# A change to a kernel

A Trainium2 kernel in Tile for eight cores. Each change is traced through the code before it is run; then its result is given, and at the end why.

## The inputs

From the reference program:

~~~python
kernel_name = 'mk_adj_resnorm_d2_adj_r2_ea862b'
~~~

The reference program's inputs, by name, type and shape, before any split over the cores:

~~~text
x: bfloat16 [4096, 256]
adj: bfloat16 [4096, 4096]
L0_gnn_W1: bfloat16 [256, 256]
L0_gnn_b1: bfloat16 [256]
L0_gnn_asrc1: bfloat16 [256]
L0_gnn_adst1: bfloat16 [256]
L0_gnn_W2: bfloat16 [256, 256]
L0_gnn_b2: bfloat16 [256]
L0_gnn_asrc2: bfloat16 [256]
L0_gnn_adst2: bfloat16 [256]
L1_gnn_wq0: bfloat16 [256, 256]
L1_gnn_bq0: bfloat16 [256]
L1_gnn_wk0: bfloat16 [256, 256]
L1_gnn_bk0: bfloat16 [256]
L1_gnn_wv0: bfloat16 [256, 256]
L1_gnn_bv0: bfloat16 [256]
L1_gnn_wres: bfloat16 [256, 256]
L1_gnn_bres: bfloat16 [256]
L1_gnn_wq1: bfloat16 [256, 256]
L1_gnn_bq1: bfloat16 [256]
L1_gnn_wk1: bfloat16 [256, 256]
L1_gnn_bk1: bfloat16 [256]
L1_gnn_wv1: bfloat16 [256, 256]
L1_gnn_bv1: bfloat16 [256]
~~~

## The kernel

This version passes the check below.

~~~python
from contextlib import ExitStack
import concourse.bass as bass
import concourse.tile as tile
from concourse import mybir
BF = mybir.dt.bfloat16
F32 = mybir.dt.float32
ALU = mybir.AluOpType
ACTF = mybir.ActivationFunctionType
AX = mybir.AxisListType
GROUPS = [list(range(8))]
SAFE = 30.0
LATE1, LATE2 = 24, 20
XW = 272
def input_shard_spec():
    return {"adj": (("core_a", "core_b", "hbm"), None)}
def kernel(tc, ins, outs):
    with ExitStack() as es:
        _body(tc, tc.nc, ins, outs[0], es)
def _weave(fg, bg, per):
    bg = iter(bg)
    for _ in fg:
        for _ in range(per):
            f = next(bg, None)
            if f is not None:
                f()
    for f in bg:
        f()
def _body(tc, nc, ins, out, es):
    V, S, G, T = nc.vector, nc.scalar, nc.gpsimd, nc.tensor
    keep = es.enter_context(tc.sbuf_pool(name="keep", bufs=1))
    work = es.enter_context(tc.sbuf_pool(name="work", bufs=2))
    ps_big = es.enter_context(tc.psum_pool(name="ps_big", bufs=4))
    ps_tp = es.enter_context(tc.psum_pool(name="ps_tp", bufs=2))
    ps_mi = es.enter_context(tc.psum_pool(name="ps_mi", bufs=2))
    def K(shape, dt, name):
        return keep.tile(shape, dt, name=name)
    def tp_tile():
        return ps_tp.tile([128, 1024], BF, name="tp")
    def mi_tile():
        return ps_mi.tile([128, 512], F32, name="mi")
    def big_tile():
        return ps_big.tile([128, 512], F32, name="big")
    adjT = K([128, 4, 8, 512], BF, "adjT")
    h1a = [K([128, 8, XW], BF, f"h1a{r}") for r in range(4)]
    ident = K([128, 128], BF, "ident")
    ones = K([128, 128], BF, "ones")
    xown = K([128, 4, 256], BF, "xown")
    h0s = K([128, 4, XW], BF, "h0s")
    x1f = K([128, 4, 256], F32, "x1f")
    h1s = K([128, 4, XW], BF, "h1s")
    x1Ts = K([128, 4, 2, 128], BF, "x1Ts")
    epsc = K([128, 4], F32, "epsc")
    V.memset(epsc[:], -0.5)
    eps5 = K([128, 1], F32, "eps5")
    V.memset(eps5[:], 1e-5)
    eroot = K([128, 1], F32, "eroot")
    pid = nc.sync.partition_id()
    G.memset(ident[:], 0.0)
    G.affine_select(out=ident[:], in_=ident[:], compare_op=ALU.not_equal, fill=1.0, base=0,
                    pattern=[[-1, 128]], channel_multiplier=1)
    G.memset(ones[:], 1.0)
    g_mask = ExitStack()
    gat = g_mask.enter_context(tc.sbuf_pool(name="gat", bufs=1))
    g_x = ExitStack()
    gx = g_x.enter_context(tc.sbuf_pool(name="gx", bufs=1))
    g_st = ExitStack()
    wst = es.enter_context(tc.sbuf_pool(name="wst", bufs=1, side="right"))
    early = g_st.enter_context(tc.sbuf_pool(name="early", bufs=1, side="right"))
    stage = g_st.enter_context(tc.sbuf_pool(name="stage", bufs=4, side="right"))
    defer1 = g_st.enter_context(tc.sbuf_pool(name="defer1", bufs=10, side="right"))
    mask = gat.tile([128, 4, 8, 512], BF, name="mask")
    h0a = [gx.tile([128, 8, XW], BF, name=f"h0a{r}") for r in range(4)]
    def load_bc(name):
        t = early.tile([128, 256], BF, name="bc_" + name)
        nc.sync.dma_start(out=t[:], in_=ins[name][:].partition_broadcast(128))
        return t
    def load_wx(name):
        t = early.tile([128, 2, 258], BF, name="wx_" + name)
        nc.sync.dma_start(out=t[:, :, 0:256], in_=ins[name].rearrange("(c p) d -> p c d", p=128))
        return t
    nc.sync.dma_start(out=xown[:], in_=ins["x"][bass.ds(pid * 512, 512), :].rearrange("(r p) d -> p r d", p=128))
    W1 = load_wx("L0_gnn_W1")
    a1s, a1d, b1b = load_bc("L0_gnn_asrc1"), load_bc("L0_gnn_adst1"), load_bc("L0_gnn_b1")
    stages = []
    def load_adj(R, after=None):
        st = stage.tile([128, 4, 512], BF, name="st")
        d = nc.sync.dma_start(out=st[:],
                              in_=ins["adj"].rearrange("(r p) j -> p r j", p=128)[:, :, R * 512:(R + 1) * 512])
        if after is not None:
            tc.add_manual_dep(d.ins, after.ins.name,
                              mybir.DependencyInfo(mybir.DependencyClass.Sync, mybir.DependencyReason.DATA),
                              reason="the row exchange goes first on the DMA rings")
        stages.append(st)
    load_adj(0)
    adiag = early.tile([128, 4, 128], BF, name="adiag")
    load_adj(1)
    W2 = load_wx("L0_gnn_W2")
    a2s, a2d = load_bc("L0_gnn_asrc2"), load_bc("L0_gnn_adst2")
    b2s = []
    def load_rest(after):
        for R in range(2, 8):
            load_adj(R, after if R == 2 else None)
        for r in range(4):
            nc.sync.dma_start(out=adiag[:, r, :],
                              in_=ins["adj"][r * 128:(r + 1) * 128, bass.ds(pid * 512 + r * 128, 128)])
        b2s.append(load_bc("L0_gnn_b2"))
    wq = [wst.tile([128, 2, 256], BF, name=f"w_wq{i}") for i in range(2)]
    wk = [wst.tile([128, 2, 256], BF, name=f"w_wk{i}") for i in range(2)]
    wv = [wst.tile([128, 2, 256], BF, name=f"w_wv{i}") for i in range(2)]
    wres = wst.tile([128, 2, 256], BF, name="w_wres")
    bqc = [K([128, 2], BF, f"c_bq{i}") for i in range(2)]
    brow = K([128, 3, 256], BF, "brow")
    G.memset(brow[:], 0.0)
    def load_attention_weights():
        for i in range(2):
            for t, w in ((wq, "wq"), (wk, "wk"), (wv, "wv")):
                nc.sync.dma_start(out=t[i][:], in_=ins[f"L1_gnn_{w}{i}"].rearrange("(c p) d -> p c d", p=128))
            nc.sync.dma_start(out=bqc[i][:], in_=ins[f"L1_gnn_bq{i}"].rearrange("(c p) -> p c", p=128),
                              allow_slow_non_contiguous=True)
        nc.sync.dma_start(out=wres[:], in_=ins["L1_gnn_wres"].rearrange("(c p) d -> p c d", p=128))
        for k, name in enumerate(("L1_gnn_bv0", "L1_gnn_bres", "L1_gnn_bv1")):
            nc.sync.dma_start(out=brow[0:1, k, :], in_=ins[name][:].unsqueeze(0))
    def score_vectors(Wm, a_s, a_d, tag):
        wc = K([128, 2, 2], F32, "wc" + tag)
        for c in range(2):
            for k, a in enumerate((a_s, a_d)):
                junk = work.tile([128, 256], F32, name="y4", bufs=5)
                V.scalar_tensor_tensor(out=junk[:], in0=Wm[:, c, 0:256], scalar=1.0, in1=a[:], op0=ALU.mult,
                                       op1=ALU.mult, accum_out=wc[:, c, k:k + 1])
        lo = K([128, 2, 2], BF, "wlo" + tag)
        V.tensor_copy(out=Wm[:, :, 256:258], in_=wc[:])
        V.tensor_tensor(out=lo[:], in0=wc[:], in1=Wm[:, :, 256:258], op=ALU.subtract)
        return lo
    def score_rows(Wm, lo, tag):
        wh = K([128, 2, 2], F32, "wh" + tag)
        wl = K([128, 2, 2], F32, "wl" + tag)
        V.tensor_copy(out=wh[:], in_=Wm[:, :, 256:258])
        V.tensor_copy(out=wl[:], in_=lo[:])
        rep = K([128, 2, 2, 128], BF, "wrep" + tag)
        for k in range(2):
            for c in range(2):
                S.activation(out=rep[:, k, c, :], in_=ones[:], func=ACTF.Copy, scale=(wh if k == 0 else wl)[:, c, 1:2])
        return rep
    def linear(Wm, lo, bb, xT, hs):
        ps = mi_tile()
        for c in range(2):
            T.matmul(ps[:, 0:258], xT[:, c, :], Wm[:, c, :], start=(c == 0), stop=False)
        for c in range(2):
            T.matmul(ps[:, 256:258], xT[:, c, :], lo[:, c, :], start=False, stop=(c == 1))
        V.tensor_tensor(out=hs[:, 0:256], in0=ps[:, 0:256], in1=bb[:], op=ALU.add)
        return V.tensor_copy(out=scores_of(hs), in_=ps[:, 256:258])
    def scores_of(rows):
        return rows[..., 258:262].bitcast(F32)
    def tpose(src):
        tp = tp_tile()
        for c in range(2):
            T.transpose(tp[:, c * 128:(c + 1) * 128], src[:, c * 128:(c + 1) * 128], ident[:])
        return tp[:, 0:256].rearrange("p (c r) -> p c r", c=2)
    def ecopy(eng, out, in_):
        if eng is S:
            S.copy(out=out, in_=in_)
        else:
            eng.tensor_copy(out=out, in_=in_)
    def gather(cc, sem, dst, src):
        i32 = mybir.dt.int32
        inc = cc.remote_dma_broadcast_einops(dst.bitcast(i32), src.bitcast(i32), remote_sem=sem,
                                             repeat="R p f -> S p R f")
        cc.wait_inc(sem, inc, acquire=[dst])
    def flatT(t):
        return t.rearrange("p c i -> p (c i)")
    cc_stack = ExitStack()
    cc = cc_stack.enter_context(tc.collective(
        replica_groups=GROUPS, sems=8, shared_outs=[t[:] for t in h0a + h1a]))
    sems = list(cc.sems)
    def gat_g_tiles(tag):
        return gat.tile([128, 512], BF, name="G" + tag), gat.tile([128, 512], F32, name="sdb" + tag)
    def gat_g(tiles, xT4, rep, a=0, b=4):
        Gt, sdb = tiles
        ps = mi_tile()
        q = slice(a * 128, b * 128)
        n = 0
        for c in range(2):
            for k in range(2):
                T.matmul(ps[:, q], rep[:, k, c, :], xT4[:, a:b, c, :], start=(n == 0), stop=(n == 3))
                n += 1
        S.activation(out=Gt[:, q], in_=ps[:, q], func=ACTF.Exp, scale=0.8)
        return lambda: S.copy(out=sdb[:, q], in_=ps[:, q])
    def adj_block(b, eng=S):
        R, rr = b // 2, b % 2
        tp = tp_tile().rearrange("p (a i) -> p a i", a=2)
        for k in range(2):
            r = rr * 2 + k
            for rt in range(4):
                T.transpose(tp[:, k, rt * 128:(rt + 1) * 128], stages[R][:, rt, r * 128:(r + 1) * 128], ident[:])
        ecopy(eng, adjT[:, rr * 2:rr * 2 + 2, R, :], tp)
    def mask_block(b):
        R, rr = b // 2, b % 2
        V.tensor_scalar(out=mask[:, rr * 2:rr * 2 + 2, R, :], in0=adjT[:, rr * 2:rr * 2 + 2, R, :], scalar1=0.0,
                        scalar2=None, op0=ALU.not_equal)
    g_order = ExitStack()
    g_order.enter_context(tc.manual_schedule())
    G.memset(h0s[:, :, 256:XW], 1.0)
    xoT = early.tile([128, 4, 2, 128], BF, name="xoT")
    for r in range(4):
        ecopy(S, xoT[:, r], tpose(xown[:, r, :]))
    lo1 = score_vectors(W1, a1s, a1d, "1")
    rep1 = score_rows(W1, lo1, "1")
    for r in range(4):
        last = linear(W1, lo1, b1b, xoT[:, r], h0s[:, r, :])
        gather(cc, sems[r], h0a[r][:], h0s[:, r, :])
    load_rest(last)
    load_attention_weights()
    G1, sdb1 = gat_g_tiles("1")
    adj_block(0)
    gat_g((G1, sdb1), xoT, rep1)
    lo2 = score_vectors(W2, a2s, a2d, "2")
    adj0 = K([128, 4], F32, "adj0")
    def own_diagonal():
        for r in range(4):
            junk = work.tile([128, 256], F32, name="y4", bufs=5)
            V.scalar_tensor_tensor(out=junk[:, 0:128], in0=adiag[:, r, :], scalar=1.0, in1=ident[:], op0=ALU.mult,
                                   op1=ALU.mult, accum_out=adj0[:, r:r + 1])
        V.tensor_scalar(out=adj0[:], in0=adj0[:], scalar1=0.0, scalar2=None, op0=ALU.is_equal)
    def gat_diag(sc, tag):
        ug = K([128, 3, 4], F32, "ug" + tag)
        Dg = gat.tile([128, 4, 128], BF, name="Dg" + tag)
        S.activation(out=ug[:, 0, :], in_=sc[:, :, 0], func=ACTF.Exp)
        S.activation(out=ug[:, 1, :], in_=sc[:, :, 0], func=ACTF.Exp, scale=0.2)
        S.activation(out=ug[:, 2, :], in_=sc[:, :, 1], func=ACTF.Exp, scale=0.8)
        yield Dg
        V.tensor_tensor(out=ug[:, 0, :], in0=ug[:, 0, :], in1=ug[:, 2, :], op=ALU.mult)
        V.tensor_tensor(out=ug[:, 0, :], in0=ug[:, 0, :], in1=ug[:, 1, :], op=ALU.max)
        V.tensor_tensor(out=ug[:, 0, :], in0=ug[:, 0, :], in1=adj0[:], op=ALU.mult)
        yield
        for r in range(4):
            S.activation(out=Dg[:, r, :], in_=ident[:], func=ACTF.Copy, scale=ug[:, 0, r:r + 1])
        yield
    def key_max(gmx, ha):
        for r in range(4):
            V.tensor_reduce(out=gmx[:, r:r + 1], in_=scores_of(ha[r]), axis=AX.XY, op=ALU.max, apply_absolute_value=True)
    def key_factors(uv, ha, r):
        s = scores_of(ha[r])
        S.activation(out=uv[:, 0, r, :], in_=s[:, :, 0], func=ACTF.Exp)
        S.activation(out=uv[:, 1, r, :], in_=s[:, :, 0], func=ACTF.Exp, scale=0.2)
        S.mul(out=uv[:, 2, r, :], in_=s[:, :, 0], mul=0.8)
        S.mul(out=uv[:, 3, r, :], in_=s[:, :, 0], mul=0.2)
    def guard(maxes, tag):
        m = K([128, 1], F32, "gm" + tag)
        V.tensor_reduce(out=m[:], in_=maxes, axis=AX.X, op=ALU.max)
        ok = K([128, 1], BF, "gok" + tag)
        V.tensor_scalar(out=ok[:], in0=m[:], scalar1=SAFE, scalar2=None, op0=ALU.is_le)
        yield
        ps = mi_tile()
        T.matmul(ps[:, 0:1], ones[:], ok[:], start=True, stop=True)
        yield
        bad = K([128, 1], mybir.dt.int32, "gbad" + tag)
        S.activation(out=bad[:], in_=ps[:, 0:1], func=ACTF.Copy, scale=-1.0, bias=128.0)
        yield bad
    def true_max_gat(Z, sc, hl, x_own, x_of, lateP):
        a = work.tile([128, 512], F32, name="El", bufs=1)
        sd = work.tile([128, 3, 4], F32, name="slow_s", bufs=1)
        nm = work.tile([128, 3, 4], F32, name="slow_m", bufs=1)
        V.tensor_copy(out=sd[:, 0, :], in_=sc[:, :, 1])
        V.tensor_scalar(out=sd[:, 1, :], in0=sc[:, :, 1], scalar1=0.2, scalar2=None, op0=ALU.mult)
        V.tensor_tensor(out=sd[:, 2, :], in0=sc[:, :, 0], in1=sc[:, :, 1], op=ALU.add)
        V.scalar_tensor_tensor(out=sd[:, 2, :], in0=sd[:, 2, :], scalar=0.2, in1=sd[:, 2, :], op0=ALU.mult, op1=ALU.max)
        V.tensor_scalar(out=nm[:, 0, :], in0=sd[:, 2, :], scalar1=-1.0, scalar2=None, op0=ALU.mult)
        def steps(use):
            with tc.For_i(0, 8) as R:
                bc = mi_tile()
                for r in range(4):
                    for q in range(2):
                        dg = work.tile([128, 128], BF, name="slow_d", bufs=2)
                        V.tensor_scalar(out=dg[:], in0=ident[:], scalar1=hl[q][:, r, bass.ds(R, 1)], scalar2=None,
                                        op0=ALU.mult)
                        T.matmul(bc[:, r * 128:(r + 1) * 128], ones[:], dg[:], start=(q == 0), stop=(q == 1))
                for rt in range(4):
                    S.activation(out=a[:], in_=bc[:], func=ACTF.Identity, bias=sd[:, 1, rt:rt + 1], scale=0.2)
                    V.scalar_tensor_tensor(out=a[:], in0=bc[:], scalar=sd[:, 0, rt:rt + 1], in1=a[:], op0=ALU.add,
                                           op1=ALU.max)
                    tp = tp_tile()
                    for r in range(4):
                        m = work.tile([128, 128], BF, name="slow_d", bufs=2)
                        V.tensor_copy(out=m[:], in_=mask[:, r, bass.ds(R, 1), rt * 128:(rt + 1) * 128]
                                      .rearrange("p a i -> p (a i)"))
                        T.transpose(tp[:, r * 128:(r + 1) * 128], m[:], ident[:])
                    pen = work.tile([128, 512], BF, name="E", bufs=5)
                    V.tensor_scalar(out=pen[:], in0=tp[:, 0:512], scalar1=-1.0, scalar2=1e30, op0=ALU.add, op1=ALU.mult)
                    V.tensor_tensor(out=a[:], in0=a[:], in1=pen[:], op=ALU.add)
                    use(R, rt)
        def row_max(R, rt):
            V.tensor_reduce(out=nm[:, 1, rt:rt + 1], in_=a[:], axis=AX.X, op=ALU.max, negate=True)
            V.tensor_tensor(out=nm[:, 0, rt:rt + 1], in0=nm[:, 0, rt:rt + 1], in1=nm[:, 1, rt:rt + 1], op=ALU.min)
        steps(row_max)
        V.tensor_tensor(out=nm[:, 2, :], in0=sd[:, 2, :], in1=nm[:, 0, :], op=ALU.add)
        S.activation(out=nm[:, 2, :], in_=nm[:, 2, :], func=ACTF.Exp)
        V.tensor_tensor(out=nm[:, 2, :], in0=nm[:, 2, :], in1=adj0[:], op=ALU.mult)
        for P in lateP:
            V.memset(P[:], 0.0)
        for rt in range(4):
            Zr = Z[rt][:, 0:257]
            if rt >= 2 and lateP:
                T.matmul(Zr, ident[:], x_own[:, rt, 0:257], start=False, stop=True)
            dg = work.tile([128, 128], BF, name="slow_d", bufs=2)
            V.tensor_scalar(out=dg[:], in0=ident[:], scalar1=nm[:, 2, rt:rt + 1], scalar2=None, op0=ALU.mult)
            T.matmul(Zr, dg[:], x_own[:, rt, 0:257], start=True, stop=False)
        def add_keys(R, rt):
            P = work.tile([128, 512], BF, name="E", bufs=5)
            S.activation(out=P[:], in_=a[:], func=ACTF.Exp, bias=nm[:, 0, rt:rt + 1], scale=1.0)
            tp = tp_tile()
            for r in range(4):
                T.transpose(tp[:, r * 128:(r + 1) * 128], P[:, r * 128:(r + 1) * 128], ident[:])
            PT = work.tile([128, 8, 128], BF, name="PT", bufs=3)
            V.tensor_copy(out=PT[:, 0:4, :], in_=tp[:, 0:512].rearrange("p (k i) -> p k i", k=4))
            for r in range(4):
                T.matmul(Z[rt][:, 0:257], PT[:, r, :], x_of(r, R), start=False, stop=False)
        steps(add_keys)
        zero = work.tile([128, 128], BF, name="slow_d", bufs=2)
        V.memset(zero[:], 0.0)
        for rt in range(2 if lateP else 4):
            T.matmul(Z[rt][:, 0:257], zero[:], x_own[:, rt, 0:257], start=False, stop=True)
    def edge_exp(Gt, sdb, uv, r, R, on_act):
        E = work.tile([128, 512], BF, name="Ex", bufs=2) if on_act else work.tile([128, 512], BF, name="E", bufs=5)
        col = [uv[:, k, r, R:R + 1] for k in range(4)]
        if on_act:
            t = work.tile([128, 512], F32, name="El", bufs=1)
            S.activation(out=t[:], in_=sdb[:], func=ACTF.Relu, bias=col[2], scale=0.8)
            S.activation(out=E[:], in_=t[:], func=ACTF.Exp, bias=col[3])
        else:
            V.tensor_scalar(out=E[:], in0=Gt[:], scalar1=col[0], scalar2=col[1], op0=ALU.mult, op1=ALU.max)
        return E
    def edge_mask(E, r, R, P, on_pool):
        (G if on_pool else V).tensor_tensor(out=P[:], in0=E[:], in1=mask[:, r, R, :], op=ALU.mult)
        return P
    def edge_mm(Z, P, rts, x, first, last):
        for rt in rts:
            T.matmul(Z[rt][:, 0:257], P[:, rt * 128:(rt + 1) * 128], x, start=first, stop=last)
    def z_tiles():
        return [big_tile() for _ in range(4)]
    def z_self(Z, Dg, xo):
        for r in range(4):
            T.matmul(Z[r][:, 0:257], Dg[:, r, :], xo[:, r, 0:257], start=False, stop=False)
    def gat_main(order, Z, Gt, sdb, uv, ha, new_p, act_tile, pool_tile, late_from, hooks):
        late, lateP, Es, Ps = [], [], {}, {}
        def mm(n):
            r, R = order[n]
            x, P = ha[r][:, R, 0:257], Ps.pop(n)
            first, last = n == mms[0], n == mms[-1]
            edge_mm(Z, P, range(4) if n < late_from else (0, 1), x, first, last)
            if n >= late_from:
                lateP.append(P)
                late.append(lambda: edge_mm(Z, P, (2, 3), x, first, last))
        late_keys = ha is h1a
        def mask_tile(n):
            if 0 <= n < 32:
                r, R = order[n]
                Ps[n] = edge_mask(Es.pop(n), r, R, new_p(n), pool_tile(n))
        mms = sorted(range(32), key=lambda n: n + (2.5 if act_tile(n) else 1.5 if pool_tile(n) else 0))
        todo = list(mms)
        for t in range(len(order) + 5):
            for f in hooks.get(t, ()):
                f()
            early_mask = t < 6 and not late_keys
            if early_mask:
                mask_tile(t - 1)
            for n, on_act in ([(k, True) for k in range(3)] if t == 0 else []) + [(t, False), (t + 3, True)]:
                if n < 32 and act_tile(n) == on_act:
                    r, R = order[n]
                    Es[n] = edge_exp(Gt, sdb, uv, r, R, on_act)
            if not early_mask:
                mask_tile(t - 1)
            if t >= 3 and todo and (t < 32 or todo[0] < 30):
                mm(todo.pop(0))
        while todo:
            mm(todo.pop(0))
        return late, lateP
    sc1, sc2 = scores_of(h0s), scores_of(h1s)
    uv1 = K([128, 4, 4, 8], F32, "uv1")
    gmx1 = K([128, 4], F32, "gmx1")
    uv2 = K([128, 4, 4, 8], F32, "uv2")
    gmx2 = K([128, 4], F32, "gmx2")
    Z = z_tiles()
    order1 = [(r, R) for r in range(4) for R in range(2)] + [(r, R) for R in range(2, 8) for r in range(4)]
    bads = {}
    def set_bad(check, tag):
        bads[tag] = next(check)
    def load_bad(tag):
        bads[tag] = nc.values_load(bads[tag][0:1, 0:1], min_val=0, max_val=128)
    hooks = {t: [] for t in range(40)}
    mask_block(0)
    key_factors(uv1, h0a, 0)
    adj_block(2)
    adj_block(1)
    hooks[17].append(own_diagonal)
    hooks[12].append(lambda: key_max(gmx1, h0a))
    hooks[2].append(lambda: mask_block(2))
    hooks[3].append(lambda: mask_block(1))
    for r in range(1, 4):
        hooks[(0, 0, 2, 4)[r]].append(lambda r=r: key_factors(uv1, h0a, r))
    for b in range(3, 16):
        t = 1 if b == 3 else 7 + (b - 4) * 14 // 10
        hooks[t].append(lambda b=b: adj_block(b))
        hooks[min(t + 3, 2 * b + 1)].append(lambda b=b: mask_block(b))
    Dg1, rep2 = [], []
    diag1 = gat_diag(sc1, "1")
    hooks[16].append(lambda: Dg1.append(next(diag1)))
    hooks[18].append(lambda: next(diag1))
    hooks[20].append(lambda: next(diag1))
    hooks[24].append(lambda: z_self(Z, Dg1[0], h0s))
    check1 = guard(gmx1[:], "1")
    hooks[18].append(lambda: next(check1))
    hooks[20].append(lambda: next(check1))
    hooks[22].append(lambda: set_bad(check1, "1"))
    hooks[30].append(lambda: load_bad("1"))
    hooks[29].append(lambda: rep2.append(score_rows(W2, lo2, "2")))
    group = []
    def new_p1(n):
        if n < LATE1:
            return defer1.tile([128, 512], BF, name="Pm")
        if (n - LATE1) % 4 == 0:
            group.append(stage.tile([128, 4, 512], BF, name="st"))
        return group[-1][:, (n - LATE1) % 4, :]
    late1, lateP1 = gat_main(order1, Z, G1, sdb1, uv1, h0a, new_p1, lambda n: False,
                              lambda n: n < 29 and n % 2 == 1, LATE1, hooks)
    rep2 = rep2[0]
    g_order.close()
    def split_scores(src):
        hb = work.tile([128, 8], BF, name="slow_b", bufs=1)
        hl = [work.tile([128, 4, 8], F32, name=f"slow_h{q}", bufs=1) for q in range(2)]
        for r in range(4):
            V.tensor_copy(out=hb[:], in_=src(r))
            V.tensor_copy(out=hl[0][:, r, :], in_=hb[:])
            V.tensor_tensor(out=hl[1][:, r, :], in0=src(r), in1=hl[0][:, r, :], op=ALU.subtract)
        return hl
    with tc.If(bads["1"]):
        true_max_gat(Z, sc1, split_scores(lambda r: scores_of(h0a[r])[:, :, 0]), h0s,
                     lambda r, R: h0a[r][:, bass.ds(R, 1), 0:257].rearrange("p a d -> p (a d)"), lateP1)
    h1T = K([128, 4, 2, 128], BF, "h1T")
    G.memset(h1s[:, :, 256:XW], 1.0)
    G2, sdb2 = gat_g_tiles("2")
    def send_h1(r):
        linear(W2, lo2, b2s[0], h1T[:, r], h1s[:, r, :])
        gather(cc, sems[4 + r], h1a[r][:], h1s[:, r, :])
    def epilogue1(late):
        rl = work.tile([128, 4], F32, name="rl", bufs=2)
        hs = [work.tile([128, 256], BF, name="Zn4", bufs=4) for _ in range(4)]
        late = iter(late)
        def pick(n):
            for _ in range(n):
                f = next(late, None)
                if f is not None:
                    f()
        def norms(a):
            for r in (a, a + 1):
                V.reciprocal(out=rl[:, r:r + 1], in_=Z[r][:, 256:257])
            S.activation(out=hs[a][:], in_=Z[a][:, 0:256], func=ACTF.Relu, scale=rl[:, a:a + 1])
            V.tensor_scalar(out=hs[a + 1][:], in0=Z[a + 1][:, 0:256], scalar1=rl[:, a + 1:a + 2], scalar2=0.0,
                            op0=ALU.mult, op1=ALU.max)
        norms(0)
        pick(3)
        ecopy(V, h1T[:, 0], tpose(hs[0]))
        ecopy(S, h1T[:, 1], tpose(hs[1]))
        send_h1(0)
        for f in late:
            f()
        norms(2)
        send_h1(1)
        sd0 = gat_g((G2, sdb2), h1T, rep2, 0, 2)
        ecopy(V, h1T[:, 2], tpose(hs[2]))
        ecopy(V, h1T[:, 3], tpose(hs[3]))
        sd1 = gat_g((G2, sdb2), h1T, rep2, 2, 4)
        key_factors(uv2, h1a, 0)
        sd0()
        sd1()
    A, qb, bvb = [], [], []
    wvT = [K([128, 2, 512], BF, "wvT0"), K([128, 2, 256], BF, "wvT1")]
    def transposed_w(w, dst):
        tp = tp_tile()
        for ci in range(2):
            for co in range(2):
                T.transpose(tp[:, (ci * 2 + co) * 128:(ci * 2 + co + 1) * 128], w[:, co, ci * 128:(ci + 1) * 128], ident[:])
        S.copy(out=dst, in_=tp[:, 0:512].rearrange("p (c o) -> p c o", c=2))
    def prep(i):
        At = K([128, 2, 256], BF, f"A{i}")
        A.append(At)
        for c in range(2):
            ps = mi_tile()
            for o in range(2):
                T.matmul(ps[:, 0:256], wq[i][:, o, c * 128:(c + 1) * 128], wk[i][:, o, :], start=(o == 0),
                         stop=(o == 1))
            S.mul(out=At[:, c, :], in_=ps[:, 0:256], mul=1.0 / 16.0)
            yield
        q = K([128, 2], F32, f"qb{i}")
        qb.append(q)
        ps = mi_tile()
        for c in range(2):
            for o in range(2):
                T.matmul(ps[:, c:c + 1], wk[i][:, o, c * 128:(c + 1) * 128], bqc[i][:, o:o + 1], start=(o == 0),
                         stop=(o == 1))
        S.mul(out=q[:], in_=ps[:, 0:2], mul=1.0 / 16.0)
        yield
        n = 512 if i == 0 else 256
        b = K([128, n], F32, f"bvb{i}")
        ps = mi_tile()
        T.matmul(ps[:, 0:n], ones[:], brow[:].rearrange("p k d -> p (k d)")[:, i * 512:i * 512 + n], start=True, stop=True)
        S.copy(out=b[:], in_=ps[:, 0:n])
        bvb.append(b)
        yield
        transposed_w(wv[i], wvT[i][:, :, 0:256])
        yield
        if i == 0:
            transposed_w(wres, wvT[0][:, :, 256:512])
            yield
    g_order = ExitStack()
    g_order.enter_context(tc.manual_schedule())
    steps, steps1 = prep(0), prep(1)
    epilogue1(late1)
    x1a = x1Ta = None
    def next_exchange():
        nonlocal cc, sems, x1a, x1Ta
        cc_stack.close()
        g_st.close()
        x1p = es.enter_context(tc.sbuf_pool(name="x1p", bufs=1, side="right", reuse_waits="tile"))
        x1a = [x1p.tile([128, 8, 256], BF, name=f"x1a{r}") for r in range(4)]
        x1Ta = [x1p.tile([128, 8, 2, 128], BF, name=f"x1Ta{r}") for r in range(4)]
        cc = cc_stack.enter_context(tc.collective(
            replica_groups=GROUPS, sems=8, shared_outs=[t[:] for t in x1a + x1Ta]))
        sems = list(cc.sems)
    g_x.close()
    g_d2 = ExitStack()
    defer2 = g_d2.enter_context(tc.sbuf_pool(name="defer2", bufs=19, reuse_waits="tile"))
    Z2 = z_tiles()
    hooks = {t: [] for t in range(40)}
    for r in range(1, 4):
        hooks[(0, 3, 8, 13)[r]].append(lambda r=r: key_factors(uv2, h1a, r))
    hooks[2].append(lambda: send_h1(2))
    hooks[4].append(lambda: send_h1(3))
    Dg2 = []
    diag2 = gat_diag(sc2, "2")
    hooks[7].append(lambda: Dg2.append(next(diag2)))
    hooks[9].append(lambda: next(diag2))
    hooks[12].append(lambda: next(diag2))
    hooks[17].append(lambda: z_self(Z2, Dg2[0], h1s))
    for t in range(8, 22, 2):
        hooks[t].append(lambda: next(steps, None))
    hooks[28].append(next_exchange)
    check2 = guard(gmx2[:], "2")
    hooks[20].append(lambda: key_max(gmx2, h1a))
    hooks[24].append(lambda: next(check2))
    hooks[26].append(lambda: next(check2))
    hooks[29].append(lambda: set_bad(check2, "2"))
    hooks[32].append(lambda: load_bad("2"))
    late2, lateP2 = gat_main([(r, R) for r in range(4) for R in range(8)], Z2, G2, sdb2, uv2, h1a,
                              lambda n: defer2.tile([128, 512], BF, name="Pm"), lambda n: n % 5 == 2,
                              lambda n: n < 29 and n % 5 in (2, 4), LATE2, hooks)
    for _ in steps:
        pass
    g_order.close()
    with tc.If(bads["2"]):
        true_max_gat(Z2, sc2, split_scores(lambda r: scores_of(h1a[r])[:, :, 0]), h1s,
                     lambda r, R: h1a[r][:, bass.ds(R, 1), 0:257].rearrange("p a d -> p (a d)"), lateP2)
    def rstd(rs, mv, k):
        V.tensor_scalar(out=rs[:, 0, k:k + 1], in0=mv, scalar1=1e-5, scalar2=None, op0=ALU.add)
        G.tensor_tensor(out=rs[:, 1, k:k + 1], in0=rs[:, 0, k:k + 1], in1=epsc[:, 0:1], op=ALU.pow)
    def make_q(i, xTr, q, eng=None):
        ps = mi_tile()
        for o in range(2):
            for c in range(2):
                T.matmul(ps[:, o * 128:(o + 1) * 128], A[i][:, c, o * 128:(o + 1) * 128], xTr[:, c, :],
                         start=(c == 0), stop=(c == 1))
        for o in range(2):
            if eng is S:
                S.activation(out=q[:, o, :], in_=ps[:, o * 128:(o + 1) * 128], func=ACTF.Identity, bias=qb[i][:, o:o + 1])
            else:
                V.tensor_scalar(out=q[:, o, :], in0=ps[:, o * 128:(o + 1) * 128], scalar1=qb[i][:, o:o + 1],
                                scalar2=None, op0=ALU.add)
    def mean_rstd(y, mv, k):
        st = work.tile([128, 6], F32, name="bst", bufs=4)
        V.bn_stats(out=st[:], in_=y)
        V.bn_aggr(out=mv[:, k, :], in_=st[:])
    g_order = ExitStack()
    g_order.enter_context(tc.manual_schedule())
    qT0 = K([128, 4, 2, 128], BF, "qT0")
    res = K([128, 4, 256], F32, "res")
    v1s = h1s
    x2Ts = x1Ts
    def e2_rows(b):
        rl = work.tile([128, 4], F32, name="rl", bufs=2)
        mv = work.tile([128, 4, 2], F32, name="bmv")
        rs = work.tile([128, 2, 4], F32, name="brs")
        ys = [work.tile([128, 256], F32, name="y4", bufs=5) for _ in range(2)]
        for k in range(2):
            V.reciprocal(out=rl[:, k:k + 1], in_=Z2[b * 2 + k][:, 256:257])
            S.activation(out=ys[k][:], in_=Z2[b * 2 + k][:, 0:256], func=ACTF.Relu, scale=rl[:, k:k + 1])
        yield
        for k in range(2):
            V.tensor_tensor(out=ys[k][:], in0=ys[k][:], in1=xown[:, b * 2 + k, :], op=ALU.add)
            mean_rstd(ys[k][:], mv, k)
            rstd(rs, mv[:, k, 1:2], k)
        yield
        xs = []
        for k in range(2):
            x = work.tile([128, 256], BF, name="Zn4", bufs=4)
            V.tensor_scalar(out=x[:], in0=ys[k][:], scalar1=mv[:, k, 0:1], scalar2=rs[:, 1, k:k + 1], op0=ALU.subtract,
                            op1=ALU.mult)
            xs.append(x)
        yield
        for k in range(2):
            r = b * 2 + k
            ecopy(V, x1Ts[:, r], tpose(xs[k]))
            gather(cc, sems[r], x1Ta[r].rearrange("p R c i -> p R (c i)"), flatT(x1Ts[:, r]))
        yield
        for k in range(2):
            r = b * 2 + k
            make_q(0, x1Ts[:, r], qT0[:, r], S)
            yield
        for k in range(2):
            r = b * 2 + k
            ps = mi_tile()
            for c in range(2):
                T.matmul(ps[:, 0:256], x1Ts[:, r, c, :], wvT[0][:, c, 0:256], start=(c == 0), stop=(c == 1))
            V.tensor_tensor(out=v1s[:, r, 0:256], in0=ps[:, 0:256], in1=bvb[0][:, 0:256], op=ALU.add)
            gather(cc, sems[4 + r], x1a[r][:], v1s[:, r, 0:256])
            yield
        for k in range(2):
            G.tensor_scalar(out=x1f[:, b * 2 + k, :], in0=ys[k][:], scalar1=mv[:, k, 0:1], scalar2=rs[:, 1, k:k + 1],
                            op0=ALU.subtract, op1=ALU.mult)
        yield
    def residual(r):
        ps = mi_tile()
        T.matmul(ps[:, 0:256], ones[:], brow[:, 1, :], start=True, stop=False)
        for c in range(2):
            T.matmul(ps[:, 0:256], x1Ts[:, r, c, :], wvT[0][:, c, 256:512], start=False, stop=(c == 1))
        S.copy(out=res[:, r, :], in_=ps[:, 0:256])
    e01, e23 = e2_rows(0), e2_rows(1)
    def run(gen, n):
        for _ in range(n):
            next(gen, None)
    run(e01, 3)
    for f in late2:
        f()
    run(e23, 1)
    run(e01, 3)
    run(e23, 1)
    g_d2.close()
    g_mask.close()
    att = es.enter_context(tc.sbuf_pool(name="att", bufs=1, reuse_waits="tile"))
    x2a = [t[:, :, 0:256] for t in h1a]
    x2Ta = [att.tile([128, 8, 2, 128], BF, name=f"x2Ta{r}") for r in range(4)]
    x2f = att.tile([128, 4, 256], F32, name="x2f")
    qT1, outs_s, v2s = h1T, xown, h0s
    def switch_exchange(n, tiles):
        nonlocal cc, sems
        cc_stack.close()
        cc = cc_stack.enter_context(tc.collective(replica_groups=GROUPS, sems=n, shared_outs=[t[:] for t in tiles]))
        sems = list(cc.sems)
    LAYERS = ((qT0, x1Ta, x1a), (qT1, x2Ta, x2a))
    Ps, stats, Zps = {}, {}, {}
    def scores(i, rt, r):
        qT, xT, _ = LAYERS[i]
        if (i, rt) not in Ps:
            Ps[i, rt] = att.tile([128, 4, 1024], BF, name="P", bufs=4)
            stats[i, rt] = work.tile([128, 2, 8], F32, name="stat", bufs=4)
        P, st = Ps[i, rt], stats[i, rt]
        tiles = []
        for h in range(2):
            ps = big_tile()
            for c in range(2):
                T.matmul(ps[:], qT[:, rt, c, :], xT[r][:, h * 4:(h + 1) * 4, c, :], start=(c == 0), stop=(c == 1))
            tiles.append(ps)
        yield
        for h, ps in enumerate(tiles):
            k = r * 2 + h
            V.tensor_reduce(out=st[:, 0, k:k + 1], in_=ps[:], axis=AX.X, op=ALU.max, negate=True)
            S.activation(out=P[:, r, h * 512:(h + 1) * 512], in_=ps[:], func=ACTF.Exp, bias=st[:, 0, k:k + 1], scale=1.0,
                         accum_out=st[:, 1, k:k + 1])
    nms = {}
    def row_max(i, rt):
        st = stats[i, rt]
        nm = nms[i, rt] = work.tile([128, 12], F32, name="nm", bufs=4)
        V.tensor_reduce(out=nm[:, 0:1], in_=st[:, 0, :], axis=AX.X, op=ALU.min)
        S.activation(out=nm[:, 1:9], in_=st[:, 0, :], func=ACTF.Exp, bias=nm[:, 0:1], scale=-1.0)
    def normalise(i, rt):
        P, st, nm = Ps[i, rt], stats[i, rt], nms[i, rt]
        junk = work.tile([128, 8], F32, name="junk4")
        V.scalar_tensor_tensor(out=junk[:], in0=nm[:, 1:9], scalar=1.0, in1=st[:, 1, :], op0=ALU.mult, op1=ALU.mult,
                               accum_out=nm[:, 9:10])
        V.reciprocal(out=nm[:, 10:11], in_=nm[:, 9:10])
        f = work.tile([128, 8], F32, name="fac", bufs=4)
        V.tensor_scalar(out=f[:], in0=nm[:, 1:9], scalar1=nm[:, 10:11], scalar2=None, op0=ALU.mult)
        for k in range(8):
            Ph = P[:, k // 2, (k % 2) * 512:(k % 2 + 1) * 512]
            if k < ((4, 2, 2, 2), (4, 3, 3, 4))[i][rt]:
                V.tensor_scalar(out=Ph, in0=Ph, scalar1=f[:, k:k + 1], scalar2=None, op0=ALU.mult)
            else:
                G.tensor_scalar(out=Ph, in0=Ph, scalar1=f[:, k:k + 1], scalar2=1.0, op0=ALU.mult, op1=ALU.mult)
    PTs = {}
    def turn(i, rt, r):
        tp = tp_tile()
        for R in range(8):
            T.transpose(tp[:, R * 128:(R + 1) * 128], Ps[i, rt][:, r, R * 128:(R + 1) * 128], ident[:])
        PT = work.tile([128, 8, 128], BF, name="PT", bufs=3)
        V.tensor_tensor(out=PT[:], in0=tp.rearrange("p (R i) -> p R i", R=8),
                        in1=adjT[:, r, :, rt * 128:(rt + 1) * 128], op=ALU.add)
        PTs[i, rt, r] = PT
    def mix(i, rt, r):
        xa = LAYERS[i][2]
        if r == 0:
            Zps[i, rt] = mi_tile()
        PT = PTs.pop((i, rt, r))
        for R in range(8):
            T.matmul(Zps[i, rt][:, 0:256], PT[:, R, :], xa[r][:, R, 0:256], start=(r == 0 and R == 0),
                     stop=(r == 3 and R == 7))
    def finish0(rt):
        Zp = Zps.pop((0, rt))
        V.scalar_tensor_tensor(out=x2f[:, rt, :], in0=Zp[:, 0:256], scalar=0.0, in1=res[:, rt, :], op0=ALU.max,
                               op1=ALU.add)
        x = work.tile([128, 256], BF, name="Zn4", bufs=4)
        S.copy(out=x[:], in_=x2f[:, rt, :])
        yield
        ecopy(V, x2Ts[:, rt], tpose(x))
        gather(cc, sems[rt], x2Ta[rt].rearrange("p R c i -> p R (c i)"), flatT(x2Ts[:, rt]))
        yield
        make_q(1, x2Ts[:, rt], qT1[:, rt])
        yield
        ps = mi_tile()
        for c in range(2):
            T.matmul(ps[:, 0:256], x2Ts[:, rt, c, :], wvT[1][:, c, :], start=(c == 0), stop=(c == 1))
        V.tensor_tensor(out=v2s[:, rt, 0:256], in0=ps[:, 0:256], in1=bvb[1][:], op=ALU.add)
        gather(cc, sems[4 + rt], x2a[rt], v2s[:, rt, 0:256])
        G.tensor_tensor(out=x2f[:, rt, :], in0=x2f[:, rt, :], in1=x1f[:, rt, :], op=ALU.add)
        yield
    def finish1(rt):
        Zp = Zps.pop((1, rt))
        x3 = work.tile([128, 256], F32, name="y4", bufs=5)
        V.scalar_tensor_tensor(out=x3[:], in0=Zp[:, 0:256], scalar=0.0, in1=x2f[:, rt, :], op0=ALU.max, op1=ALU.add)
        mv = work.tile([128, 4, 2], F32, name="bmv")
        rs = work.tile([128, 2, 4], F32, name="brs")
        mean_rstd(x3[:], mv, 0)
        S.activation(out=rs[:, 0, 0:1], in_=mv[:, 0, 1:2], func=ACTF.Sqrt, bias=eps5[:])
        V.reciprocal(out=rs[:, 1, 0:1], in_=rs[:, 0, 0:1])
        yield
        V.tensor_scalar(out=outs_s[:, rt, :], in0=x3[:], scalar1=mv[:, 0, 0:1], scalar2=rs[:, 1, 0:1],
                        op0=ALU.subtract, op1=ALU.mult)
        parts = ((0, 128),) if rt < 3 else ((0, 64), (64, 128))
        for k, (a, b) in enumerate(parts):
            gather(cc, sems[rt + k], x1a[rt][a:b], outs_s[a:b, rt, :])
            nc.sync.dma_start(out=out.rearrange("(R r p) d -> r p R d", r=4, p=128)[rt][a:b], in_=x1a[rt][a:b])
        yield
    units = [[(0, 0), (1, 0), (0, 1), (1, 1), (0, 2), (0, 3), (1, 2), (1, 3)]
             + [(rt, r) for rt in (2, 3) for r in range(4)],
             [(0, 0), (1, 0), (0, 1), (1, 1), (2, 0), (2, 1), (0, 2), (1, 2), (2, 2), (3, 0), (0, 3), (1, 3), (3, 1),
              (3, 2), (2, 3), (3, 3)]]
    pend, seen, fins = [], [], []
    begun = []
    def begin_s(i):
        u = units[i].pop(0)
        begun.append((u, scores(i, *u)))
        next(begun[-1][1])
    def run_pend():
        for f in pend:
            f()
        pend.clear()
    def emit_s(i, hold=False):
        if not units[i] and not begun:
            return
        if not begun:
            begin_s(i)
        (rt, r), g = begun.pop(0)
        next(g, None)
        if not hold:
            run_pend()
        seen.append((i, rt))
        if seen.count((i, rt)) == 4:
            row_max(i, rt)
            pend.append(lambda: normalise(i, rt))
    def step():
        while fins and next(fins[0], 0) == 0:
            fins.pop(0)
    def slot(i, u, n):
        if u == 0:
            begin_s(n[0])
        ready = len(pend)
        if u < 16:
            turn(i, u // 4, u % 4)
        for k in n:
            emit_s(k, True)
        step()
        if u > 0:
            mix(i, (u - 1) // 4, (u - 1) % 4)
            if u % 4 == 0:
                fins.append((finish0, finish1)[i](u // 4 - 1))
                step()
        if i == 1:
            ready = 1 if u in (0, 5, 7) else 0
        for f in pend[:ready]:
            f()
        del pend[:ready]
    residual(0)
    begin_s(0)
    begin_s(0)
    emit_s(0)
    run(e23, 2)
    run(e23, 1)
    emit_s(0)
    run(e23, 1)
    emit_s(0)
    run(e01, 2)
    emit_s(0)
    run(e01, 1)
    emit_s(0)
    run(e23, 1)
    emit_s(0)
    run(e23, 1)
    emit_s(0)
    run(e23, 1)
    next(steps1)
    emit_s(0)
    ahead = {8: [1], 11: [1], 12: [1], 13: [1], 15: [1], 16: [1]}
    for u in range(17):
        if u == 4:
            switch_exchange(8, h1a + x2Ta)
        if u < 4:
            next(steps1)
        if u in (8, 9, 13):
            residual((0, 8, 9, 13).index(u))
        slot(0, u, [0] if u < 8 else ahead.get(u, []))
    run_pend()
    for _ in range(6):
        emit_s(1)
        step()
    while fins:
        step()
    for u in range(17):
        if u == 4:
            switch_exchange(5, x1a)
        slot(1, u, [1] if units[1] else [])
        if u == 3:
            S.activation(out=eroot[:], in_=eps5[:], func=ACTF.Sqrt)
    while fins:
        step()
    g_order.close()
    cc_stack.close()
~~~

## The check

Each version is built for the chip and then run in the instruction-level simulator with its race detector on. The run must end, and the outputs must be finite and agree with the reference within bounds. A version can fail by a data race, a semaphore race, a deadlock, NaN or inf, wrong values, a read of memory that it has not written, or a refusal by the build. The simulator fills memory that was never written with NaN and refuses most reads of bytes that still belong to an earlier tile. Tile gives a tile its slot at its first write; tiles of one tag take their slots in the order in which the code first writes them, while other ready work may be reordered; a deadlock over slots is found when the kernel is built. The race detector takes semaphore waits and drains, with what follows from them, as order. Queue order serves between TensorE's matmuls and transposes, except in the row-tile case below; on another engine it does not order a compute instruction's write after an earlier compute instruction's read, whatever the distance. It also counts as data races, when nothing orders them, two engines on one PSUM bank and 32-partition quadrant, reads included; two matmuls from different row tiles of one tiling mode into one bank and quadrant; and two Pool instructions in which different Q7 cores both read or both write the same 16 partitions, the cores being counted from each operand's start partition. A wait on an engine's compute instruction covers its earlier compute instructions. Most reads of SBUF or PSUM bytes last written under another tensor's name are refused, padding included.

## Change 1, to the kernel above

~~~diff
--- before.py
+++ after.py
@@ -55,6 +55,13 @@
     V.memset(eps5[:], 1e-5)
     eroot = K([128, 1], F32, "eroot")
     pid = nc.sync.partition_id()
+    busy = K([128, 512], BF, "busy")
+    V.memset(busy[:], 0.0)
+    def warm(ps, n, N=512):
+        for _ in range(n):
+            T.matmul(ps[:, 0:N], busy[:, 0:128], busy[:, 0:N], start=True, stop=True)
+    idle = big_tile()
+    warm(idle, 7)
     G.memset(ident[:], 0.0)
     G.affine_select(out=ident[:], in_=ident[:], compare_op=ALU.not_equal, fill=1.0, base=0,
                     pattern=[[-1, 128]], channel_multiplier=1)
@@ -94,12 +101,12 @@
     load_adj(0)
     adiag = early.tile([128, 4, 128], BF, name="adiag")
     load_adj(1)
-    W2 = load_wx("L0_gnn_W2")
-    a2s, a2d = load_bc("L0_gnn_asrc2"), load_bc("L0_gnn_adst2")
-    b2s = []
+    W2s, b2s = [], []
     def load_rest(after):
         for R in range(2, 8):
             load_adj(R, after if R == 2 else None)
+            if R == 4:
+                W2s.extend((load_wx("L0_gnn_W2"), load_bc("L0_gnn_asrc2"), load_bc("L0_gnn_adst2")))
         for r in range(4):
             nc.sync.dma_start(out=adiag[:, r, :],
                               in_=ins["adj"][r * 128:(r + 1) * 128, bass.ds(pid * 512 + r * 128, 128)])
@@ -141,10 +148,14 @@
             for c in range(2):
                 S.activation(out=rep[:, k, c, :], in_=ones[:], func=ACTF.Copy, scale=(wh if k == 0 else wl)[:, c, 1:2])
         return rep
-    def linear(Wm, lo, bb, xT, hs):
-        ps = mi_tile()
-        for c in range(2):
-            T.matmul(ps[:, 0:258], xT[:, c, :], Wm[:, c, :], start=(c == 0), stop=False)
+    def linear(Wm, lo, bb, xT, hs, ps=None):
+        if ps is None:
+            ps = mi_tile()
+            for c in range(2):
+                T.matmul(ps[:, 0:258], xT[:, c, :], Wm[:, c, :], start=(c == 0), stop=False)
+        else:
+            for c in range(2):
+                T.matmul(ps[:, 256:258], xT[:, c, :], Wm[:, c, 256:258], start=(c == 0), stop=False)
         for c in range(2):
             T.matmul(ps[:, 256:258], xT[:, c, :], lo[:, c, :], start=False, stop=(c == 1))
         V.tensor_tensor(out=hs[:, 0:256], in0=ps[:, 0:256], in1=bb[:], op=ALU.add)
@@ -204,16 +215,22 @@
     for r in range(4):
         ecopy(S, xoT[:, r], tpose(xown[:, r, :]))
     lo1 = score_vectors(W1, a1s, a1d, "1")
+    feats = []
+    for r in range(2):
+        feats.append(mi_tile())
+        for c in range(2):
+            T.matmul(feats[r][:, 0:256], xoT[:, r, c, :], W1[:, c, 0:256], start=(c == 0), stop=(c == 1))
+    warm(idle, 2)
     rep1 = score_rows(W1, lo1, "1")
     for r in range(4):
-        last = linear(W1, lo1, b1b, xoT[:, r], h0s[:, r, :])
+        last = linear(W1, lo1, b1b, xoT[:, r], h0s[:, r, :], feats[r] if r < 2 else None)
         gather(cc, sems[r], h0a[r][:], h0s[:, r, :])
     load_rest(last)
     load_attention_weights()
     G1, sdb1 = gat_g_tiles("1")
     adj_block(0)
     gat_g((G1, sdb1), xoT, rep1)
-    lo2 = score_vectors(W2, a2s, a2d, "2")
+    W2, lo2s = W2s[0], []
     adj0 = K([128, 4], F32, "adj0")
     def own_diagonal():
         for r in range(4):
@@ -319,18 +336,19 @@
         V.memset(zero[:], 0.0)
         for rt in range(2 if lateP else 4):
             T.matmul(Z[rt][:, 0:257], zero[:], x_own[:, rt, 0:257], start=False, stop=True)
-    def edge_exp(Gt, sdb, uv, r, R, on_act):
-        E = work.tile([128, 512], BF, name="Ex", bufs=2) if on_act else work.tile([128, 512], BF, name="E", bufs=5)
+    def edge_exp(Gt, sdb, uv, r, R, on_act, E=None, q=slice(0, 512)):
+        if E is None:
+            E = work.tile([128, 512], BF, name="Ex", bufs=2) if on_act else work.tile([128, 512], BF, name="E", bufs=5)
         col = [uv[:, k, r, R:R + 1] for k in range(4)]
         if on_act:
             t = work.tile([128, 512], F32, name="El", bufs=1)
             S.activation(out=t[:], in_=sdb[:], func=ACTF.Relu, bias=col[2], scale=0.8)
             S.activation(out=E[:], in_=t[:], func=ACTF.Exp, bias=col[3])
         else:
-            V.tensor_scalar(out=E[:], in0=Gt[:], scalar1=col[0], scalar2=col[1], op0=ALU.mult, op1=ALU.max)
+            V.tensor_scalar(out=E[:, q], in0=Gt[:, q], scalar1=col[0], scalar2=col[1], op0=ALU.mult, op1=ALU.max)
         return E
-    def edge_mask(E, r, R, P, on_pool):
-        (G if on_pool else V).tensor_tensor(out=P[:], in0=E[:], in1=mask[:, r, R, :], op=ALU.mult)
+    def edge_mask(E, r, R, P, on_pool, q=slice(0, 512)):
+        (G if on_pool else V).tensor_tensor(out=P[:, q], in0=E[:, q], in1=mask[:, r, R, q], op=ALU.mult)
         return P
     def edge_mm(Z, P, rts, x, first, last):
         for rt in rts:
@@ -340,13 +358,13 @@
     def z_self(Z, Dg, xo):
         for r in range(4):
             T.matmul(Z[r][:, 0:257], Dg[:, r, :], xo[:, r, 0:257], start=False, stop=False)
-    def gat_main(order, Z, Gt, sdb, uv, ha, new_p, act_tile, pool_tile, late_from, hooks):
+    def gat_main(order, Z, Gt, sdb, uv, ha, new_p, act_tile, pool_tile, late_from, hooks, halves=0):
         late, lateP, Es, Ps = [], [], {}, {}
         def mm(n):
             r, R = order[n]
             x, P = ha[r][:, R, 0:257], Ps.pop(n)
             first, last = n == mms[0], n == mms[-1]
-            edge_mm(Z, P, range(4) if n < late_from else (0, 1), x, first, last)
+            edge_mm(Z, P, (2, 3) if n < halves else range(4) if n < late_from else (0, 1), x, first, last)
             if n >= late_from:
                 lateP.append(P)
                 late.append(lambda: edge_mm(Z, P, (2, 3), x, first, last))
@@ -354,9 +372,18 @@
         def mask_tile(n):
             if 0 <= n < 32:
                 r, R = order[n]
-                Ps[n] = edge_mask(Es.pop(n), r, R, new_p(n), pool_tile(n))
+                if n < halves:
+                    edge_mask(Es.pop(n), r, R, Ps[n], False, hi)
+                else:
+                    Ps[n] = edge_mask(Es.pop(n), r, R, new_p(n), pool_tile(n))
         mms = sorted(range(32), key=lambda n: n + (2.5 if act_tile(n) else 1.5 if pool_tile(n) else 0))
         todo = list(mms)
+        lo, hi = slice(0, 256), slice(256, 512)
+        for n in range(halves):
+            r, R = order[n]
+            Es[n] = edge_exp(Gt, sdb, uv, r, R, False, None, lo)
+            Ps[n] = edge_mask(Es[n], r, R, new_p(n), False, lo)
+            edge_mm(Z, Ps[n], (0, 1), ha[r][:, R, 0:257], n == mms[0], False)
         for t in range(len(order) + 5):
             for f in hooks.get(t, ()):
                 f()
@@ -366,7 +393,7 @@
             for n, on_act in ([(k, True) for k in range(3)] if t == 0 else []) + [(t, False), (t + 3, True)]:
                 if n < 32 and act_tile(n) == on_act:
                     r, R = order[n]
-                    Es[n] = edge_exp(Gt, sdb, uv, r, R, on_act)
+                    Es[n] = edge_exp(Gt, sdb, uv, r, R, on_act, Es.get(n), hi if n < halves else slice(0, 512))
             if not early_mask:
                 mask_tile(t - 1)
             if t >= 3 and todo and (t < 32 or todo[0] < 30):
@@ -412,7 +439,8 @@
     hooks[20].append(lambda: next(check1))
     hooks[22].append(lambda: set_bad(check1, "1"))
     hooks[30].append(lambda: load_bad("1"))
-    hooks[29].append(lambda: rep2.append(score_rows(W2, lo2, "2")))
+    hooks[22].append(lambda: lo2s.append(score_vectors(*W2s, "2")))
+    hooks[29].append(lambda: rep2.append(score_rows(W2, lo2s[0], "2")))
     group = []
     def new_p1(n):
         if n < LATE1:
@@ -439,7 +467,7 @@
     G.memset(h1s[:, :, 256:XW], 1.0)
     G2, sdb2 = gat_g_tiles("2")
     def send_h1(r):
-        linear(W2, lo2, b2s[0], h1T[:, r], h1s[:, r, :])
+        linear(W2, lo2s[0], b2s[0], h1T[:, r], h1s[:, r, :])
         gather(cc, sems[4 + r], h1a[r][:], h1s[:, r, :])
     def epilogue1(late):
         rl = work.tile([128, 4], F32, name="rl", bufs=2)
@@ -468,8 +496,10 @@
         sd0 = gat_g((G2, sdb2), h1T, rep2, 0, 2)
         ecopy(V, h1T[:, 2], tpose(hs[2]))
         ecopy(V, h1T[:, 3], tpose(hs[3]))
+        warm(Z[0], 2)
+        key_factors(uv2, h1a, 0)
         sd1 = gat_g((G2, sdb2), h1T, rep2, 2, 4)
-        key_factors(uv2, h1a, 0)
+        warm(Z[0], 1)
         sd0()
         sd1()
     A, qb, bvb = [], [], []
@@ -552,7 +582,7 @@
     hooks[32].append(lambda: load_bad("2"))
     late2, lateP2 = gat_main([(r, R) for r in range(4) for R in range(8)], Z2, G2, sdb2, uv2, h1a,
                               lambda n: defer2.tile([128, 512], BF, name="Pm"), lambda n: n % 5 == 2,
-                              lambda n: n < 29 and n % 5 in (2, 4), LATE2, hooks)
+                              lambda n: n < 29 and n % 5 in (2, 4), LATE2, hooks, 2)
     for _ in steps:
         pass
     g_order.close()
~~~

### Trace

1. Hunks, in order.
- `busy` is a new `keep` tile, [128,512] BF, 1024 B per partition. `idle = big_tile()` takes one `big` slot, with 7 matmuls into it.
- W2, asrc2 and adst2 loads move into `load_rest`, after R == 4.
- `linear` gains `ps`; `feats` takes two `mi` tiles early; two more `warm(idle)` matmuls are added.
- `lo2` becomes `lo2s`, filled at hook 22 and read at hook 29 and in `send_h1`.
- `edge_exp`, `edge_mask` and `gat_main` gain column halves (`halves=2` in layer 2 only).
- `epilogue1` gains `warm(Z[0], 2)`, then `warm(Z[0], 1)`, and `key_factors(uv2, h1a, 0)` moves up.

2. Warm matmuls. `V.memset(busy[:], 0.0)` writes all 512 columns before `busy[:, 0:128]` and `busy[:, 0:N]` are read. Both operands are BF in SBUF, the output is 512 fp32, one bank. Legal.

3. Does `idle` starve `Z`? `ps_big` has 4 slots: idle takes one, Z[0..2] three, and Z[3] needs idle's. The last access of idle is `warm(idle, 2)`, before `score_rows`, ahead of any Z write. It closes.

4. `feats`. `ps_mi` has 2 slots and both are taken by r = 0, 1. No other `mi` tile is first written before `linear(r=0)`; `score_rows` uses only ScalarE into SBUF. r = 2 takes feats[0]'s slot after V has read `ps[:, 256:258]`. In the else branch, the matmul into 256:258 with `start=(c == 0)` clears the bank's written bits but not its data, as the Trainium skill's PSUM page states, and columns 0:256 receive no later matmul. The values stand. `W1[:, c, 0:256]` does not touch the score columns.

5. W2 order. `load_rest(last)` runs before `W2 = W2s[0]`, so the list is filled. Hook 22 runs `score_vectors(*W2s, "2")`, three arguments plus the tag; hook 29 reads `lo2s[0]`. W2's columns 256:258 are written in hook 22, before `score_rows` and `send_h1` read them. On the sync queue the W2 load sits behind adj R=4, which needs stage R=0 released by adj_blocks 0 and 1. Neither needs W2, so no cycle forms.

6. Halves, layer 2. Order n=0,1 is (0,0),(0,1). `act_tile` (n%5==2) and `pool_tile` (n%5 in 2,4) are false for both. Pre-loop: E[:, 0:256] from G2 columns 0:256, P[:, 0:256], matmuls for rt 0,1. `mms[0]` is 0, so Z2[0] and Z2[1] start there. At t=0 `Es.get(0)` returns the same E and fills 256:512; at t=1 `mask_tile(0)` fills P's upper half; at t=3 `mm(0)` runs rt (2,3) with first true, starting Z2[2] and Z2[3]. n=1 follows with first false. Middle trip n=12: act tile, `Es.get(12)` is None, full slice, all four row tiles. n=31: `n >= late_from`, (0,1) now, (2,3) deferred. No half is read unwritten and no product is counted twice.

7. Layer 1: `halves=0`, so the new loop is empty and slices are full. `group[-1][:, k, :]` indexed by `[:, q]` has two dimensions. Closed.

8. `warm(Z[0], ..)`. Z[0]'s last reader is in `norms(0)`; later late matmuls write only Z[2] and Z[3]. Tile orders the write after those reads, and the new Z2 tile on the slot waits for the release. Order is earlier to later in the manual schedule, so no cycle. `key_factors(uv2, h1a, 0)` waits for the row-0 gather that every core sends in `send_h1(0)`, before this point. Closed.

9. Space: `busy` grows the permanent pool. Where is the peak? `g_x.close()` is followed by `defer2` (19 buffers) while `early`, `stage` and `defer1` stay open until `hooks[28].append(next_exchange)` runs `g_st.close()`. Sum per partition, each tile padded to 32 B.

10. `keep`: adjT 32768, h1a 17408, ident and ones 512, xown 2048, h0s 2176, x1f 4096, h1s 2176, x1Ts 2048: 63232. epsc, eps5, eroot 96; bqc 64; brow 1536: 64928. wc, wlo 128; wh, wl 128; two wrep 2048: 67232. ug 128, adj0 32, guard tiles 192, uv 1024, gmx 64: 68672. h1T 2048, wvT 3072, A 2048, qb 64, bvb 3072, qT0 2048, res 4096: 85120. With `busy`: 86144.

11. `work`: y4 5120, El 2048, slow_s and slow_m 128, slow_d 512, E 5120, PT 6144, Ex 2048, slow_b 32, slow_h 256, rl 64, Zn4 2048, bmv 64, brs 64, bst 128, stat 256, nm 256, junk4 64, fac 128: 24480. `gat`: mask 32768, G 2048, sdb 4096, Dg 2048: 40960. Right side: wst 7168; early 3072 + 2112 + 1024 + 2048 = 8256; stage 16384; defer1 10240: 42048.

12. With `gx` (17408): 86144 + 24480 + 40960 + 17408 + 42048 = 211040. The limit is 224 KiB less the 16 KiB descriptor scratch, about 208 KiB by the Trainium skill's SBUF page, roughly 212992 B. This fits.

13. With `defer2` (19456) instead: 86144 + 24480 + 40960 + 19456 + 42048 = 213088, 96 B over 212992. Without `busy` it is 212064, which fits with 928 B left, consistent with the passing version. The 1024 B of `busy` are more than the 928 B that were left.

14. Could the regions not coexist? `defer2` is entered right after `g_x.close()`, and its first tiles are now written in the pre-loop, before hook 28. `defer1` and `stage` hold layer-1 late tiles until `epilogue1`, but their pools close only at hook 28. `keep` and `work` live to the end. The overlap is real in code order. What remains uncertain is the exact usable figure and the padding of small tiles, since 96 B decide.

15. Weighing. Dataflow, PSUM groups, slots and exchanges all close. The one fault is the space total at the opening of `defer2`, met at build before anything runs. The forecast is a refusal for lack of SBUF, with doubt because the margin is narrow.

Verdict before the run: the build refuses it (chance of passing: 32 in 100).

### Result

The version was refused by the build.

~~~text
ValueError: Not enough space for pool "defer2" with 19 kb per partition, max_allocated=0 in MemoryType.SB. There was 18.75 kb per partition left
Pool allocated at kernel.py:670
~~~

## Trying a fix

Steps 9 and 13 found this fault: `busy = K([128, 512], BF, "busy")` adds 1024 B to `keep`, and `defer2` wants 19 kb where the message leaves 18.75 kb. The shortage is 256 B, not 96. `busy` must leave the space that coexists with `defer2`; `gx` closes just before it.

~~~diff
--- before.py
+++ after.py
@@ -56,11 +56,4 @@
     eroot = K([128, 1], F32, "eroot")
     pid = nc.sync.partition_id()
-    busy = K([128, 512], BF, "busy")
-    V.memset(busy[:], 0.0)
-    def warm(ps, n, N=512):
-        for _ in range(n):
-            T.matmul(ps[:, 0:N], busy[:, 0:128], busy[:, 0:N], start=True, stop=True)
-    idle = big_tile()
-    warm(idle, 7)
     G.memset(ident[:], 0.0)
     G.affine_select(out=ident[:], in_=ident[:], compare_op=ALU.not_equal, fill=1.0, base=0,
@@ -78,4 +71,11 @@
     mask = gat.tile([128, 4, 8, 512], BF, name="mask")
     h0a = [gx.tile([128, 8, XW], BF, name=f"h0a{r}") for r in range(4)]
+    busy = gx.tile([128, 512], BF, name="busy")
+    V.memset(busy[:], 0.0)
+    def warm(ps, n, N=512):
+        for _ in range(n):
+            T.matmul(ps[:, 0:N], busy[:, 0:128], busy[:, 0:N], start=True, stop=True)
+    idle = big_tile()
+    warm(idle, 7)
     def load_bc(name):
         t = early.tile([128, 256], BF, name="bc_" + name)
~~~

With `busy` out of `keep`, 19.75 kb are left for `defer2`, which needs 19. `gx` grows from 17408 to 18432 B in the same region and fits. The last `warm` stands in `epilogue1`, before `g_x.close()`, so the `defer2` tile on those bytes waits only for earlier matmuls. The pools after it see the passing version's space. What remains is a fault that the refusal hid, in the `feats` bank, the halves or the moved loads. Chance of passing: 82 in 100.

The patched version passed the check.

The run confirms that the shortage was the fault and that the full-width `busy` fits in `gx`. The patch cures the fault; the patched version was not run on a chip. Every hunk is kept; one `defer2` tile now shares bytes with `busy` and waits for its last `warm`. Narrowing `busy` to 256 columns in `keep` would free 512 B, at the price of shorter matmuls. No hunk was tested alone.

## Why change 1 failed

A pool's whole size must fit at the moment it is opened, beside every pool still open; this comes from the refusal itself. Before the change the same pools stood open at this point, and the kernel was protected by the room that the new permanent tile took: with it, `defer2` would have had 768 B over.

On a chip. The build refuses this version, so no program exists and nothing reaches a chip.

The trace in hindsight. The forecast was right. Step 13 decided it: `busy` against the room left when `defer2` opens.

Step 13's "96 B over 212992" is false against the message: 19456 − 19200 = 256 B. Its "928 B left" should be 768 B. The trace's listed tiles recount to 193632 B before `defer2`, so the 160 B gap lies in step 12's limit of 212992 B, or in padding or an allocation that is not printed. The runs do not say which.

Step 14's "`defer1` and `stage` hold layer-1 late tiles" is false for `defer1`: `if n < LATE1` sends only tiles below 24 there, and late tiles come from `stage`.

Step 4's "`score_rows` uses only ScalarE into SBUF" is false: it also fills `wh` and `wl` with `V.tensor_copy`. Those writes are in SBUF too, so its conclusion about the `mi` slots stands.

The refusal came before anything ran. The patched version's pass bears out the trace's finding that the dataflow, PSUM groups, slots and exchanges close.

To carry over. When a change adds a tile to a pool, add up the open pools in bytes at that pool's own opening and at each pool opening while it stays open, and where a few hundred bytes decide, do not trust the sum, since it may miss what the code does not print.
